# A change to a kernel

A Trainium2 kernel in Tile. Each change is traced through the code before it is run; then its result is given, and at the end why.

## The reference

~~~python
import numpy as np
import jax
import jax.numpy as jnp
def _softmax(x, axis=-1):
    return jax.nn.softmax(x, axis=axis)
def _gelu(x):
    return jax.nn.gelu(x, approximate=True)
def _silu(x):
    return jax.nn.silu(x)
def _sigmoid(x):
    return jax.nn.sigmoid(x)
def _layernorm(x, axis=-1, eps=1e-5):
    m = jnp.mean(x, axis=axis, keepdims=True)
    v = jnp.var(x, axis=axis, keepdims=True)
    return (x - m) / jnp.sqrt(v + eps)
def _scatter_add(tgt, idx, src, axis=0):
    return tgt.at[idx].add(src)
def _segment_sum(src, seg, n):
    return jax.ops.segment_sum(src, seg, n)
kernel_name = 'mk_adj_resnorm_d2_adj_512_0f5a5e'
def setup_inputs(seed: int = 0):
    np.random.seed(seed)
    _w = jnp.asarray
    def _rec_inputs():
        import jax
        import jax.numpy as jnp
        _gk = jax.random.key(seed)
        x = -0.0002928 + 1 * jax.random.normal(jax.random.fold_in(_gk, 1), (2708, 512), jnp.float32)
        _a = jax.random.bernoulli(jax.random.fold_in(_gk, 2), 0.00295421, (2708, 2708))
        _a = jnp.logical_or(_a, jnp.eye(2708, dtype=bool))
        _af = _a.astype(jnp.float32)
        _af = _af * jax.random.uniform(jax.random.fold_in(_gk, 3), (2708, 2708), jnp.float32, 0.05, 1)
        adj = _af
        return x, adj
    x, adj = _rec_inputs()
    def _L0_gnn_setup():
        import jax, jax.numpy as jnp
        import numpy as np
        N = 8192
        DIN = 512
        DOUT = 512
        key = jax.random.key(seed)
        k1, k2, k3 = jax.random.split(key, 3)
        x = jax.random.normal(k1, (N, DIN), dtype=jnp.float32)
        adj = jax.random.uniform(k2, (N, N), dtype=jnp.float32)
        W = jax.random.normal(k3, (DIN, DOUT), dtype=jnp.float32) * (1.0 / np.sqrt(DIN))
        b = jnp.zeros((DOUT,), dtype=jnp.float32)
        return {'x': x, 'adj': adj, 'W': W, 'b': b}
    _L0_gnn_all = _L0_gnn_setup()
    _L0_gnn_in = {k: v for k, v in _L0_gnn_all.items() if k in ('W', 'b', )}
    del _L0_gnn_all
    def _L1_gnn_setup():
        import jax, jax.numpy as jnp
        import numpy as np
        N = 4096
        D = 512
        H = 4
        NEG = -10000000000.0
        ALPHA = 0.3
        key = jax.random.key(seed)
        ks = jax.random.split(key, 8)
        nodes = jax.random.normal(ks[0], (N, D), dtype=jnp.float32)
        adj = (jax.random.uniform(ks[1], (N, N)) < 0.01).astype(jnp.float32)
        adj = jnp.maximum(adj, jnp.eye(N, dtype=jnp.float32))
        s = 0.05
        W_node = jax.random.normal(ks[2], (D, D), dtype=jnp.float32) * s
        b_node = jnp.zeros((D,), dtype=jnp.float32)
        K = jax.random.normal(ks[3], (H, D, D), dtype=jnp.float32) * s
        A_self = jax.random.normal(ks[4], (H, D), dtype=jnp.float32) * s
        A_neigh = jax.random.normal(ks[5], (H, D), dtype=jnp.float32) * s
        return {'nodes': nodes, 'adj': adj, 'W_node': W_node, 'b_node': b_node, 'K': K, 'A_self': A_self, 'A_neigh': A_neigh, 'num_heads': H}
    _L1_gnn_all = _L1_gnn_setup()
    _L1_gnn_in = {k: v for k, v in _L1_gnn_all.items() if k in ('W_node', 'b_node', 'K', 'A_self', 'A_neigh', )}
    del _L1_gnn_all
    return {
        "x": x,
        "adj": adj,
        "L0_gnn_W": _L0_gnn_in["W"],
        "L0_gnn_b": _L0_gnn_in["b"],
        "L1_gnn_W_node": _L1_gnn_in["W_node"],
        "L1_gnn_b_node": _L1_gnn_in["b_node"],
        "L1_gnn_K": _L1_gnn_in["K"],
        "L1_gnn_A_self": _L1_gnn_in["A_self"],
        "L1_gnn_A_neigh": _L1_gnn_in["A_neigh"],
    }
def reference(x, adj, L0_gnn_W, L0_gnn_b, L1_gnn_W_node, L1_gnn_b_node, L1_gnn_K, L1_gnn_A_self, L1_gnn_A_neigh):
    import jax
    import jax.numpy as jnp
    def _L0_gnn_ref(x, adj, W, b):
        import jax, jax.numpy as jnp
        import numpy as np
        N = 8192
        DIN = 512
        DOUT = 512
        rowsum = adj.sum(axis=1)
        d_inv_sqrt = jnp.where(rowsum > 0, rowsum ** (-0.5), 0.0)
        normalized_adj = d_inv_sqrt[:, None] * adj * d_inv_sqrt[None, :]
        support = normalized_adj @ x
        out = support @ W + b
        return jax.nn.relu(out)
    def _L1_gnn_ref(nodes, adj, W_node, b_node, K, A_self, A_neigh, num_heads):
        import jax, jax.numpy as jnp
        import numpy as np
        N = 4096
        D = 512
        H = 4
        NEG = -10000000000.0
        ALPHA = 0.3
        x = nodes @ W_node + b_node
        feats = jnp.einsum('nd,hdf->hnf', x, K)
        s = jnp.einsum('hnf,hf->hn', feats, A_self) + jnp.einsum('hnf,hf->hn', feats, A_neigh)
        s = jnp.where(s > 0, s, ALPHA * s)
        logits = s[:, :, None] + NEG * (1.0 - adj)[None]
        attn = jax.nn.softmax(logits, axis=-1)
        out = jnp.einsum('hij,hjf->hif', attn, feats)
        out = jnp.mean(out, axis=0)
        return jax.nn.relu(out)
    x = _layernorm(x + _L0_gnn_ref(x, adj, L0_gnn_W, L0_gnn_b), axis=-1)
    x = _layernorm(x + _L1_gnn_ref(x, adj, L1_gnn_W_node, L1_gnn_b_node, L1_gnn_K, L1_gnn_A_self, L1_gnn_A_neigh, 4), axis=-1)
    return x
~~~

## The kernel

This version passes the check below. Parts that the changes do not touch are left out, as marked.

~~~python
from contextlib import ExitStack
import concourse.bass as bass
import concourse.tile as tile
from concourse import mybir
from concourse.ap import dram_disjoint_views
from concourse.masks import make_identity
from concourse._compat import with_exitstack
F32 = mybir.dt.float32
I32 = mybir.dt.int32
U32 = mybir.dt.uint32
BF16 = mybir.dt.bfloat16
AF = mybir.ActivationFunctionType
ALU = mybir.AluOpType
AX = mybir.AxisListType
P = 128
TINY = 1.1754943508222875e-38
EPS = 1e-5
NEG = -10000000000.0
GAP = -200.0
CAP = 128
EARLY = 17
NLATE = 5
DIRECT = 2
FOUND = 7
# ... lines 25 to 36 left out
):
    nc = tc.nc
    N, D = x.shape
    H = K.shape[0]
    ND = D // P
    NB = -(-N // P)
    T = 3
    CUT = [0, 7 * P, 14 * P, N]
    NL = T + 1
    NR = N // P + 2 + NLATE
    NS = N // P
    GROUPS = [0, 4, 12, NB]
    def rows(ib):
        return min(P, N - ib * P)
    def parts(ib):
        pr, r0 = rows(ib), ib * P
        cut = pr // 16 * 16
        return [(lo, hi, r0) for lo, hi in ((0, cut), (cut, pr)) if lo < hi]
    def load(t, src, ib, queue=None):
        for lo, hi, r0 in parts(ib):
            (queue or nc.sync).dma_start(out=t[lo:hi], in_=src[r0 + lo : r0 + hi, :])
    def store(dst, t, ib, queue=None):
        for lo, hi, r0 in parts(ib):
            (queue or nc.sync).dma_start(out=dst[r0 + lo : r0 + hi, :], in_=t[lo:hi])
    in_order = ExitStack()
    in_order.enter_context(tc.manual_schedule())
    const = ctx.enter_context(tc.tile_pool(name="const", bufs=1))
    small = ctx.enter_context(tc.tile_pool(name="small", bufs=4))
    dram = ctx.enter_context(tc.tile_pool(name="dram", bufs=1, space=bass.MemoryType.DRAM))
    m_sb = const.tile([P, ND, D], F32, name="m_sb")
    b_3 = const.tile([T, D], BF16, name="b_3")
    c_3 = const.tile([T, D], BF16, name="c_3")
    v_d = dram.tile([N, D], F32, name="v_d")
    u_d = dram.tile([N, D], F32, name="u_d")
    h_d = dram.tile([N // P * P, D], F32, name="h_d")
    out_views = dram_disjoint_views(out, NLATE + 1)
    ident = const.tile([P, P], F32, name="ident")
    make_identity(nc, ident)
    half_neg = const.tile([P, 8], F32, name="half_neg")
    nc.gpsimd.memset(half_neg, -0.5)
    ones = const.tile([P, 1], F32, name="ones")
    nc.gpsimd.memset(ones, 1.0)
    sums = const.tile([P, NB], F32, name="sums")
    dinv = const.tile([P, NB], F32, name="dinv")
    aii = const.tile([P, NB], F32, name="aii")
    vals = const.tile([P, NB, T, 8], F32, name="vals")
    ats = const.tile([P, NB, T, 8], U32, name="ats")
    cols = const.tile([P, NB, T, FOUND], U32, name="cols")
    scaled = const.tile([P, NB, T, FOUND], F32, name="scaled")
    self_d = const.tile([P, NB], F32, name="self_d")
    flag = const.tile([P, NB], F32, name="flag")
    idx = const.tile([P, NB], U32, name="idx")
    bad = const.tile([P, 2 * NB + 3], F32, name="bad")
    tot = const.tile([P, NR], F32, name="tot")
    nms = const.tile([P, NR], F32, name="nms")
    sqs = const.tile([P, NR], F32, name="sqs")
    rss = const.tile([P, NR], F32, name="rss")
    nbs = const.tile([P, NR], F32, name="nbs")
    bad_i = const.tile([1, 1], I32, name="bad_i")
# ... lines 96 to 111 left out
    before = const.tile([P, P], BF16, name="before")
    every = const.tile([P, P], BF16, name="every")
    place = const.tile([P, P], F32, name="place")
    place_1 = const.tile([P, P, 16], BF16, name="place_1")
    third = const.tile([P, T, 1], F32, name="third")
    count_1 = const.tile([P, 1, FOUND], F32, name="count_1")
    own_row = const.tile([P, NB], F32, name="own_row")
    packed = const.tile([P, NB, T, FOUND - DIRECT, 6], BF16, name="packed")
    about = const.tile([P, NB, 5], BF16, name="about")
# ... lines 121 to 123 left out
    )
    small_numbers = {"allow_small_or_imprecise_dtypes": True}
    nc.gpsimd.iota(place, pattern=[[1, P]], base=0, channel_multiplier=0, **small_numbers)
    nc.gpsimd.iota(place_1, pattern=[[1, P], [0, 16]], base=1, channel_multiplier=0, **small_numbers)
# ... lines 128 to 142 left out
    p_acc = main.enter_context(tc.tile_pool(name="p_acc", bufs=3, space=bass.MemoryType.PSUM))
    p_po = main.enter_context(tc.tile_pool(name="p_po", bufs=2, space=bass.MemoryType.PSUM))
    p_one = main.enter_context(tc.tile_pool(name="p_one", bufs=1, space=bass.MemoryType.PSUM))
    hE = main.enter_context(tc.tile_pool(name="hE", bufs=1))
    NE = 8
    h_early = hE.tile([P, NE, D], F32, name="h_early")
    read = ExitStack()
    SLOTS = 9
    apool = read.enter_context(tc.tile_pool(name="apool", bufs=1))
    def turn(src, pr, copy):
        ps = p_one.tile([P, ND, P], F32, name="tp")
        for f in range(ND):
            nc.tensor.transpose(ps[:, f, :pr], src[:pr, f * P : (f + 1) * P], ident[:pr, :pr])
        sT = turned.tile([P, ND, P], F32, name="sT", bufs=2)
        copy(sT[:, :, :pr], ps[:, :, :pr])
        return sT
    def times(sT, pr, wt, row_3=None, po=None):
        if po is None:
            po = p_po.tile([P, D], F32, name="po")
        if row_3 is not None:
            start_from(po, pr, row_3)
        for f in range(ND):
            nc.tensor.matmul(
                po[:pr], sT[:, f, :pr], wt[:, f, :], start=(f == 0 and row_3 is None), stop=(f == ND - 1)
            )
        return po
    def stir(n):
        ps = p_po.tile([P, D], F32, name="po")
        for _ in range(n):
            nc.tensor.transpose(ps[:, :P], ident, ident)
    def pieces(dst, src):
        left = wpool.tile([T, D], F32, name="left_3", bufs=1)
        piece = wpool.tile([T, D], BF16, name="piece_3", bufs=1)
        nc.vector.tensor_copy(left, src[:T])
        for k in range(T):
            nc.vector.tensor_copy(piece, left)
            if k == 0:
                nc.vector.tensor_scalar(dst, piece, ident[:T, 0:1], None, op0=ALU.mult)
            else:
                nc.vector.scalar_tensor_tensor(dst, piece, ident[:T, k : k + 1], dst, op0=ALU.mult, op1=ALU.add)
            if k < T - 1:
                nc.vector.tensor_sub(left, left, piece)
    def start_from(ps, pr, row_3):
        nc.tensor.matmul(ps[:pr], every[:T, :pr], row_3, start=True, stop=False)
    def root(dst, src, own=None):
        pr, w = src.shape[0], src.shape[1]
        if own is not None:
            nc.gpsimd.tensor_tensor(src, src, own, op=ALU.add)
        pos = small.tile([P, 2], F32, name="pos")[:pr, :w]
        nc.gpsimd.tensor_scalar(pos, src, 0.0, None, op0=ALU.is_gt)
        nc.gpsimd.tensor_scalar(dst, src, TINY, None, op0=ALU.max)
        nc.gpsimd.tensor_tensor(dst, dst, half_neg[:pr, :w], op=ALU.pow)
        nc.gpsimd.tensor_tensor(dst, dst, pos, op=ALU.mult)
    blocks_a = {}
    scanned = [0]
    n_loaded = [0]
    slot = [0]
    def next_slot(shape):
        t = apool.tile([P, N], F32, name=f"a{slot[0] % SLOTS}")
        slot[0] += 1
        if shape is not None:
            t = t[:, : ND * D].rearrange("p (c d) -> p c d", c=ND)
        return t
    def feed_at():
        return feed[0] - 1 if feed else NB
    def load_blocks():
        while n_loaded[0] < min(NB, scanned[0] + SLOTS, feed_at()):
            i = n_loaded[0]
            blocks_a[i] = next_slot(None)
            load(blocks_a[i], adj, i)
            n_loaded[0] += 1
    def sum_rows(ib):
        pr = rows(ib)
        nc.scalar.activation(junk_b[:pr], blocks_a[ib][:pr], AF.Copy, accum_out=sums[:pr, ib : ib + 1])
    def under_0(ib):
        pr = rows(ib)
        nc.scalar.activation(
            junk_b[:pr], blocks_a[ib][:pr], AF.Relu, scale=-1.0, accum_out=bad[:pr, NB + ib : NB + ib + 1]
        )
    def diagonal(ib):
        pr = rows(ib)
        sub = blocks_a[ib][:pr, ib * P : ib * P + pr]
        nc.gpsimd.affine_select(
            out=sub, in_=sub, compare_op=ALU.not_equal, fill=0.0, base=0, pattern=[[1, pr]], channel_multiplier=-1
        )
    def find(ib, t):
        pr = rows(ib)
        part = blocks_a[ib][:pr, CUT[t] : CUT[t + 1]]
        nc.vector.max(out=vals[:pr, ib, t, :], in_=part)
        nc.vector.max_index(out=ats[:pr, ib, t, :], in_max=vals[:pr, ib, t, :], in_values=part)
    REST = FOUND - DIRECT
    places, bases, lists = {}, {}, {}
    def pack_1(lo, hi):
        n = hi - lo
        V = vals[:, lo:hi]
        m = search.tile([P, n, T, FOUND], F32, name="m")
        nc.vector.tensor_scalar(m, V[:, :, :, :FOUND], 0.0, None, op0=ALU.is_gt)
        cnt = search.tile([P, n, T], F32, name="cnt")
        nc.vector.tensor_reduce(cnt, m, axis=AX.X, op=ALU.add)
        c4 = search.tile([P, n, T], F32, name="c4")
        nc.vector.tensor_scalar(c4, cnt, 4.0, 0.0, op0=ALU.subtract, op1=ALU.max)
        nc.vector.tensor_scalar(cnt, cnt, float(DIRECT), 0.0, op0=ALU.subtract, op1=ALU.max)
        cb = search.tile([P, n, NL], BF16, name="cb")
# ... lines 246 to 248 left out
        ps = p_po.tile([P, D], F32, name="po")
# ... lines 250 to 253 left out
    def pack_2(lo, hi):
# ... lines 255 to 266 left out
        qr = search.tile([P, n, T, REST, 2], U32, name="qr")
# ... lines 268 to 271 left out
        V = scaled[:, lo:hi, :, DIRECT:]
        left = search.tile([P, n, T, REST], F32, name="left")
# ... lines 274 to 277 left out
    def pack_3(lo, hi):
        n = hi - lo
        base, m, c4 = bases.pop(lo)
        e16 = places[lo] = search.tile([P, n, 16], BF16, name="places", bufs=3)
# ... lines 282 to 290 left out
        off = search.tile([P, n, T], F32, name="off")
# ... lines 292 to 301 left out
        most = search.tile([P, n], F32, name="most")
        nc.vector.tensor_reduce(most, e, axis=AX.XY, op=ALU.max)
        nc.vector.tensor_scalar(most, most, float(P), None, op0=ALU.is_gt)
        eighth = search.tile([P, n], F32, name="eighth")
# ... lines 306 to 309 left out
    def hot(ib):
        lo = max(g for g in GROUPS if g <= ib)
        h_t = hots[ib] = search.tile([P, P, 16], BF16, name="hot", bufs=2)
        e = places[lo][:, ib - lo, :].unsqueeze(1).to_broadcast([P, P, 16])
        nc.vector.tensor_tensor(h_t, place_1, e, op=ALU.is_equal)
    def enlist(ib):
        ls = sheets[ib] = p_one.tile([P, D], F32, name="ls")
# ... lines 317 to 328 left out
    def listed(ib):
        t = search.tile([P, NL, 6], F32, name="sheet", bufs=6)
        nc.vector.tensor_copy(t, sheets.pop(ib)[:, : NL * 6].rearrange("p (n c) -> p n c", c=6))
        col = search.tile([P, NL], U32, name="l_col", bufs=6)
        val = search.tile([P, NL], F32, name="l_val", bufs=6)
        nc.vector.scalar_tensor_tensor(col, t[:, :, 1], float(P), t[:, :, 2], op0=ALU.mult, op1=ALU.add)
        nc.vector.tensor_reduce(val, t[:, :, 3:], axis=AX.X, op=ALU.add)
        lists[ib] = t[:, :, 0], col, val
    finds = [(ib, t) for ib in range(NB) for t in range(T)]
    def search_next():
        ib, t = finds.pop(0)
        find(ib, t)
        if t == T - 1:
            under_0(ib)
            scanned[0] = ib + 1
            load_blocks()
    def group(lo):
        hi = GROUPS[GROUPS.index(lo) + 1]
        pack_1(lo, hi)
        pack_2(lo, hi)
        pack_3(lo, hi)
        if hi == NB:
            nc.vector.memset(flag[: N - full, NS:], 1.0)
    def search_for(i):
        load_blocks()
        while i not in blocks_a:
            search_next()
    search = main.enter_context(tc.tile_pool(name="search", bufs=1, side="right"))
    s_pool = main.enter_context(tc.tile_pool(name="s_pool", bufs=1, side="right"))
    lists_p = search
    junk_b = search.tile([P, N], BF16, name="junk_b")
    setup = ExitStack()
    wpool = setup.enter_context(tc.tile_pool(name="wpool", bufs=1, side="right"))
    turned = wpool
    b_col = wpool.tile([P, ND], F32, name="b_col")
    w_sb = wpool.tile([P, ND, D], F32, name="w_sb")
# ... lines 365 to 368 left out
    def m_load(k):
        if k == 0:
            nc.sync.dma_start(out=w_node, in_=W_node.rearrange("(c p) e -> p c e", p=P))
            nc.sync.dma_start(out=km, in_=K[0].rearrange("(c p) e -> p c e", p=P))
            nc.sync.dma_start(out=b_col, in_=b_node.rearrange("(e p) -> p e", p=P))
        else:
            nc.gpsimd.dma_start(out=km, in_=K[k].rearrange("(c p) e -> p c e", p=P), accum_op=ALU.add)
    def turn_weight(e):
        ps = p_po.tile([P, D], F32, name="po")
        for d in range(ND):
            nc.tensor.transpose(ps[:, d * P : (d + 1) * P], w_node[:, d, e * P : (e + 1) * P], ident)
        nc.scalar.activation(wT[:, e, :], ps, AF.Copy, scale=1.0 / H)
    def weights(d):
        ps = p_po.tile([P, D], F32, name="po")
        for e in range(ND):
            nc.tensor.matmul(ps, wT[:, e, d * P : (d + 1) * P], km[:, e, :], start=(e == 0), stop=(e == ND - 1))
        nc.scalar.copy(m_sb[:, d, :], ps)
    b_e = []
    def bias_1():
        ps = p_po.tile([P, D], F32, name="po")
        for e in range(ND):
            nc.tensor.matmul(ps[:T], b_e[e], km[:, e, :], start=(e == 0), stop=(e == ND - 1))
        c_row = wpool.tile([T, D], F32, name="c_row")
        nc.scalar.copy(c_row, ps[:T])
        return c_row
    def b_columns():
        for e in range(ND):
            t = wpool.tile([P, T], F32, name="b_e", bufs=ND)
            nc.gpsimd.tensor_scalar(t, ident[:, :T], 0.0, 1.0 / H, op0=ALU.mult, op1=ALU.add)
            nc.gpsimd.tensor_scalar(t, t, b_col[:, e : e + 1], None, op0=ALU.mult)
            b_e.append(t)
    def load_x(i):
        xs[i] = wpool.tile([P, D], F32, name="x", bufs=6)
        load(xs[i], x, i)
# ... lines 403 to 408 left out
    def value(i):
        pr = rows(i)
        vt = wpool.tile([P, D], F32, name="vt", bufs=3)
        nc.scalar.activation(vt[:pr], pos_w.pop(i)[:pr], AF.Copy, scale=dinv[:pr, i : i + 1])
        store(v_d, vt, i, nc.gpsimd if i < NB - 3 else nc.sync)
        if i == 0:
            nc.gpsimd.dma_start(out=u_d[full:N, :], in_=vt[: N - full])
    M_AT = (3, 7, 10, 13)
    b_row = wpool.tile([T, D], F32, name="b_row")
# ... lines 418 to 422 left out
    for i in range(NB):
# ... lines 424 to 430 left out
        pos_w[i] = times(xT.pop(i), pr, w_sb, po=p_acc.tile([P, D], F32, name="acc"))
# ... lines 432 to 443 left out
        elif i == NB - 1:
            pieces(c_3, c_row)
        for _ in range(2 if i else 1):
            if finds[0][0] <= i and len(finds) > 3 * (NB - 12):
                search_next()
        if i == 11:
            group(0)
        elif i in (13, 14):
            hot(i - 13)
        elif i in (15, 16):
            enlist(i - 15)
            listed(i - 15)
        elif i == NB - 2:
            group(GROUPS[1])
    value(NB - 1)
    for d in range(ND):
        weights(d)
    for _ in range(4):
        search_next()
    setup.close()
    pool2 = main.enter_context(tc.tile_pool(name="pool2", bufs=1, side="right"))
    turned = pool2
    gs, ss, own, acc = {}, {}, {}, {}
    h_of = {}
    CHUNKS = [("d", t, r) if r < DIRECT else ("l", t) for t in range(T) for r in range(DIRECT + 1)] + [("l", T)]
    def reach(t):
        return CUT[t + 1] if t < T else N
    def fetch(t, pr, ap, src):
        nc.gpsimd.indirect_dma_start(
            out=t[:pr], out_offset=None, in_=src, in_offset=bass.IndirectOffsetOnAxis(ap=ap, axis=0)
        )
    ring = [0]
    def row_space():
        ring[0] += 1
        if late is not None and ring[0] % 2:
            return late.tile([P, D], F32, name="g2", bufs=12)
        return pool2.tile([P, D], F32, name="g", bufs=12)
    def fetch_chunk(ib, c):
        kind, t = CHUNKS[c][:2]
        g = gs[ib, c] = row_space()
        if kind == "d":
            pr = rows(ib)
            fetch(g, pr, cols[:pr, ib, t, CHUNKS[c][2] : CHUNKS[c][2] + 1], v_d[: reach(t), :])
        else:
            fetch(g, P, lists[ib][1][:, t : t + 1], v_d[: reach(t), :])
    def small_matrix(ib, c):
        kind, t = CHUNKS[c][:2]
        pr = rows(ib)
        s = ss[ib, c] = s_pool.tile([P, P], F32, name="s", bufs=12)
        if kind == "d":
# ... lines 494 to 496 left out
            )
        else:
            row, _, val = lists[ib]
            nc.vector.tensor_scalar(
                s[:, :pr], place[:, :pr], row[:, t : t + 1], val[:, t : t + 1], op0=ALU.is_equal, op1=ALU.mult
            )
    def add_chunk(ib, c):
        pr = rows(ib)
        if c == 0:
            acc[ib] = p_acc.tile([P, D], F32, name="acc")
            if bias_on_pe(ib):
                start_from(acc[ib], pr, b_3)
        k = pr if CHUNKS[c][0] == "d" else P
        nc.tensor.matmul(
            acc[ib][:pr],
            ss.pop((ib, c))[:k, :pr],
            gs.pop((ib, c))[:k],
            start=(c == 0 and not bias_on_pe(ib)),
            stop=(c == len(CHUNKS) - 1),
        )
    def load_own(ib):
        if ib < NS:
            vs = pool2.tile([P, D], F32, name="vs", bufs=2)
            xr = pool2.tile([P, D], F32, name="xr", bufs=2)
            load(vs, v_d, ib)
            load(xr, x, ib)
            own[ib] = vs, xr
    def bias_on_pe(ib):
        return ib < 9
    def own_term(ib):
        pr = rows(ib)
        vs = own[ib][0]
        if not bias_on_pe(ib):
            nc.vector.scalar_tensor_tensor(
                vs[:pr], vs[:pr], self_d[:pr, ib : ib + 1], b_bc[:pr], op0=ALU.mult, op1=ALU.add
            )
    def norm_1(n, pr, t, ac, vs, xr):
        if bias_on_pe(n):
            nc.vector.scalar_tensor_tensor(
                vs[:pr], vs[:pr], self_d[:pr, n : n + 1], ac[:pr], op0=ALU.mult, op1=ALU.add
            )
        else:
            nc.vector.tensor_add(vs[:pr], ac[:pr], vs[:pr])
        nc.vector.scalar_tensor_tensor(
            t[:pr], vs[:pr], 0.0, xr[:pr], op0=ALU.max, op1=ALU.add, accum_out=tot[:pr, n : n + 1]
        )
        spread(n, pr, t, xr)
    def spread(n, pr, t, junk):
        s = slice(n, n + 1)
        nc.scalar.activation(nms[:pr, s], tot[:pr, s], AF.Copy, scale=-1.0 / D)
        nc.scalar.activation(junk[:pr], t[:pr], AF.Square, bias=nms[:pr, s], accum_out=sqs[:pr, s])
        nc.scalar.activation(sqs[:pr, s], sqs[:pr, s], AF.Copy, scale=1.0 / D, bias=EPS)
    def norm_2(lo, hi, pr):
        s = slice(lo, hi)
        nc.gpsimd.tensor_tensor(rss[:pr, s], sqs[:pr, s], half_neg[:pr, : hi - lo], op=ALU.pow)
        if hi - lo > 1:
            nc.gpsimd.tensor_tensor(nbs[:pr, s], nms[:pr, s], rss[:pr, s], op=ALU.mult)
        else:
            nc.scalar.activation(nbs[:pr, s], nms[:pr, s], AF.Copy, scale=rss[:pr, s])
    def norm_3(n, pr, t):
        nc.scalar.activation(
            t[:pr], t[:pr], AF.Identity, bias=nbs[:pr, n : n + 1], scale=rss[:pr, n : n + 1]
        )
    def norm_v(n, pr, t):
        nc.vector.tensor_scalar(
            t[:pr], t[:pr], rss[:pr, n : n + 1], nbs[:pr, n : n + 1], op0=ALU.mult, op1=ALU.add
        )
    def space(ib):
        if ib not in h_of:
            h_of[ib] = h_early[:, ib, :] if ib < NE else h_late[:, ib - NE, :]
        return h_of[ib]
    hTs = {}
    def turn_h(ib):
        hTs[ib] = turn(space(ib), P if ib == L else rows(ib), nc.scalar.copy)
    def u_rows(ib):
        pr = P if ib == L else rows(ib)
        ut = dl["u"] if ib == L else pool2.tile([P, D], F32, name="ut", bufs=2)
        if searching[0]:
            po = times(hTs.pop(ib), pr, m_sb, c_3)
            nc.scalar.copy(ut[:pr], po[:pr])
        else:
            po = times(hTs.pop(ib), pr, m_sb)
            nc.vector.tensor_add(ut[:pr], po[:pr], c_bc[:pr])
        if ib == L:
            put(ut, u_d[:, :], dl["put"][:, NLATE:])
        elif L in u_done:
            put(ut, u_d[:, :], dl["own"][:, ib : ib + 1])
        else:
            store(u_d, ut, ib)
        u_done.add(ib)
    L = NS
    dl = {}
    def col():
        return search.tile([P, NB], F32, name="col", bufs=8)
    searching = [True]
    u_done = set()
    def largest():
        best, nxt, sel, lower, dif = (col() for _ in range(5))
        j = dl["j"] = search.tile([P, NB], F32, name="largest")
        nc.vector.tensor_copy(best, vals[:, :, 0, 0])
        nc.vector.tensor_copy(nxt, vals[:, :, 0, 1])
        nc.vector.tensor_copy(j, cols[:, :, 0, 0])
        for t in range(1, T + 1):
            other = vals[:, :, t, 0] if t < T else aii
            at_t = cols[:, :, t, 0] if t < T else own_row
            nc.vector.tensor_tensor(sel, other, best, op=ALU.is_gt)
            nc.vector.tensor_tensor(lower, other, best, op=ALU.min)
            nc.vector.tensor_max(nxt, nxt, lower)
            if t < T:
                nc.vector.tensor_max(nxt, nxt, vals[:, :, t, 1])
            nc.vector.tensor_max(best, best, other)
            nc.vector.tensor_tensor(dif, at_t, j, op=ALU.subtract)
            nc.vector.tensor_mul(dif, dif, sel)
            nc.vector.tensor_add(j, j, dif)
        nc.vector.tensor_copy(idx, j)
        nc.vector.tensor_scalar(best, best, 1.0, -NEG, op0=ALU.subtract, op1=ALU.mult)
        nc.vector.tensor_scalar(nxt, nxt, 1.0, -NEG, op0=ALU.subtract, op1=ALU.mult)
        nc.vector.tensor_sub(nxt, nxt, best)
        nc.vector.tensor_scalar(bad[:, : NB - 1], nxt[:, : NB - 1], GAP, None, op0=ALU.is_ge)
        pr = rows(NB - 1)
        nc.vector.tensor_scalar(bad[:pr, NB - 1 : NB], nxt[:pr, NB - 1 :], GAP, None, op0=ALU.is_ge)
    def rank_1():
        qr = search.tile([P, NB, 2], U32, name="qr_l")
        nc.vector.tensor_scalar(qr[:, :, 0], idx, 7, None, op0=ALU.logical_shift_right)
        nc.vector.tensor_scalar(qr[:, :, 1], idx, P - 1, None, op0=ALU.bitwise_and)
        nc.vector.tensor_copy(about[:, :, 2:4], qr)
        kind = dl["kind"] = search.tile([P, 2, NB], BF16, name="kind")
        is_late, free = col(), col()
        nc.vector.tensor_copy(kind[:, 0, :], flag)
        nc.vector.tensor_scalar(is_late, dl["j"], float(EARLY * P), None, op0=ALU.is_ge)
        nc.vector.tensor_scalar(free, flag, -1.0, 1.0, op0=ALU.mult, op1=ALU.add)
        nc.vector.tensor_mul(kind[:, 1, :], is_late, free)
    def rank_1b():
        ps = dl["ps"] = p_po.tile([P, D], F32, name="po")
        both = dl["kind"].rearrange("p a b -> p (a b)")
        nc.tensor.matmul(ps[:, : 2 * NB], before, both, start=True, stop=True)
        nc.tensor.matmul(ps[:, 3 * NB : 5 * NB], every, both, start=True, stop=True)
    PAD = 16
    def rank_2():
        ps = dl["ps"]
        runs = [late.tile([P, 2, PAD + NB], F32, name=f"run{n}") for n in range(2)]
# ... lines 638 to 642 left out
        shift = 1
        while shift < NB:
            a, t = runs[n], runs[1 - n]
            nc.vector.tensor_add(t[:, :, PAD:], a[:, :, PAD:], a[:, :, PAD - shift : PAD - shift + NB])
            shift *= 2
            n = 1 - n
        incl = runs[n]
        for a, cap in ((0, CAP), (1, NLATE * P)):
            at = 2 * NB + a
            nc.vector.tensor_scalar(bad[:, at : at + 1], incl[:, a, PAD + NB - 1 :], float(cap), None, op0=ALU.is_gt)
        rank = search.tile([P, 2, NB], F32, name="rank")
# ... lines 654 to 659 left out
        nc.vector.tensor_scalar(seg, rank[:, 1, :], float(P), None, op0=ALU.is_gt)
        for k in range(2, NLATE):
            nc.vector.scalar_tensor_tensor(seg, rank[:, 1, :], float(k * P), seg, op0=ALU.is_gt, op1=ALU.add)
        lane = col()
        nc.vector.scalar_tensor_tensor(lane, seg, float(-P), rank[:, 1, :], op0=ALU.mult, op1=ALU.add)
        rank_b = dl["rank"] = search.tile([P, 2, 16], BF16, name="rank_b")
        nc.vector.memset(rank_b, 0.0)
        nc.vector.tensor_add(rank_b.rearrange("p a b -> p (a b)")[:, :NB], lane, rank[:, 0, :])
        which = late.tile([P, NB, NLATE + 1], BF16, name="which")
        for k in range(NLATE):
            nc.vector.scalar_tensor_tensor(
                which[:, :, k], seg, float(k), dl["kind"][:, 1, :], op0=ALU.is_equal, op1=ALU.mult
            )
        nc.vector.tensor_copy(which[:, :, NLATE], dl["kind"][:, 0, :])
        told = dl["told"] = late.tile([P, NB, NLATE + 1, 5], BF16, name="told")
        shape = [P, NB, NLATE + 1, 5]
        nc.vector.tensor_tensor(
            told,
# ... lines 678 to 681 left out
    def rank_3():
        dl["hot"] = []
        for a in range(2):
            h_t = search.tile([P, P, 16], BF16, name="hot", bufs=2)
            e = dl["rank"][:, a, :].unsqueeze(1).to_broadcast([P, P, 16])
            nc.vector.tensor_tensor(h_t, place_1, e, op=ALU.is_equal)
            dl["hot"].append(h_t)
    def rank_3b():
        dl["ls"] = p_one.tile([P, D], F32, name="ls")
        for ib in range(NB):
            nc.tensor.matmul(
                dl["ls"][:, : (NLATE + 1) * 5],
                dl["hot"][ib // 16][:, :, ib % 16],
                dl["told"][:, ib, :, :].rearrange("p a b -> p (a b)"),
                start=(ib == 0),
                stop=(ib == NB - 1),
                skip_group_check=True,
            )
    def rank_4():
        K = NLATE + 1
        t = search.tile([P, K, 5], F32, name="l_sheet")
        nc.vector.tensor_copy(t, dl["ls"][:, : K * 5].rearrange("p (k c) -> p k c", c=5))
        row, other = col()[:, :K], col()[:, :K]
        to_read = search.tile([P, K], U32, name="to_read")
        to_put = search.tile([P, K], U32, name="to_put")
        top_l = search.tile([P, K], U32, name="top_l")
        put_own = search.tile([P, NB], U32, name="put_own")
# ... lines 709 to 714 left out
        nc.vector.scalar_tensor_tensor(put_own, flag, float(N), own_row, op0=ALU.mult, op1=ALU.add)
        dl.update(read=to_read, put=to_put, top=top_l, own=put_own)
        at = slice(2 * NB + 2, 2 * NB + 3)
        nc.vector.tensor_reduce(bad[:, at], aii, axis=AX.X, op=ALU.min)
        nc.vector.tensor_scalar(bad[:, at], bad[:, at], 0.0, None, op0=ALU.is_lt)
    def listed_a():
        dl["a"] = late.tile([P, N], F32, name="l_a")
        fetch(dl["a"], P, dl["read"][:, NLATE:], adj[:, :])
        dl["x"] = late.tile([P, D], F32, name="l_x")
        fetch(dl["x"], P, dl["read"][:, NLATE:], x[:, :])
    def listed_sum():
        s2 = dl["s2"] = late.tile([P, 1], F32, name="l_s")
        nc.scalar.activation(junk_b, dl["a"], AF.Copy, accum_out=s2)
    def listed_root():
        dl["d"] = late.tile([P, 1], F32, name="l_d")
        root(dl["d"], dl["s2"])
    def listed_v(jb):
        if jb < NB:
            t = dl["v", jb] = late.tile([P, D], F32, name="l_v", bufs=6)
            load(t, v_d, jb)
    def listed_turn(jb):
        kr = rows(jb)
        ps = p_po.tile([P, D], F32, name="po")[:, :P]
        nc.tensor.transpose(ps[:kr, :], dl["a"][:, jb * P : jb * P + kr], ident)
        t = dl["t", jb] = late.tile([P, P], F32, name="l_t", bufs=4)
        nc.scalar.copy(t[:kr], ps[:kr, :])
        dl.setdefault("turned", []).append(jb)
    def listed_product(jb):
        kr = rows(jb)
        if jb == 0:
            dl["acc"] = p_one.tile([P, D], F32, name="acc_l")
        nc.tensor.matmul(
            dl["acc"], dl.pop(("t", jb))[:kr], dl.pop(("v", jb))[:kr], start=(jb == 0), stop=(jb == NB - 1)
        )
        listed_v(jb + 6)
        if jb == NB - 1:
            listed_norm()
    def listed_norm():
        t = h_of[L] = late.tile([P, D], F32, name="l_h")
        dl["u"] = late.tile([P, D], F32, name="l_u")
        nc.vector.scalar_tensor_tensor(t, dl["acc"], dl["d"], b_bc, op0=ALU.mult, op1=ALU.add)
        nc.vector.scalar_tensor_tensor(
            t, t, 0.0, dl["x"], op0=ALU.max, op1=ALU.add, accum_out=tot[:, L : L + 1]
        )
        spread(L, P, t, dl["x"])
    def put(t, dst, rows_at):
        nc.gpsimd.indirect_dma_start(
            out=dst,
            out_offset=bass.IndirectOffsetOnAxis(ap=rows_at, axis=0),
            in_=t,
            in_offset=None,
            bounds_check=N - 1,
            oob_is_err=False,
        )
    ys = {}
    def y_fetch(n):
        ys[n] = row_space()
        nc.gpsimd.indirect_dma_start(
            out=ys[n],
            out_offset=None,
            in_=u_d[: EARLY * P, :],
            in_offset=bass.IndirectOffsetOnAxis(ap=idx[:, n : n + 1], axis=0),
            bounds_check=EARLY * P - 1,
            oob_is_err=False,
        )
    def y_1(n):
        t = h_of[n]
        nc.vector.scalar_tensor_tensor(t, ys[n], 0.0, t, op0=ALU.max, op1=ALU.add, accum_out=tot[:, n : n + 1])
        spread(n, P, t, ys.pop(n))
    def y_3(n):
        (norm_3 if n % 2 else norm_v)(n, P, h_of[n])
    GROUP = 3
    early_y = []
    for n in range(NS + GROUP + 4):
        piece = []
        if n < NS:
            piece.append(lambda n=n: y_fetch(n))
        k = n - 3
        if 0 <= k < NS:
            piece.append(lambda k=k: y_1(k))
        k = n - 5
        if k >= 0 and k % GROUP == GROUP - 1 and k < NS:
            piece.append(lambda k=k: norm_2(k - GROUP + 1, k + 1, P))
        if k >= GROUP - 1:
            for q in range(k - GROUP + 1, k - GROUP + 2):
                if q < NS:
                    piece.append(lambda q=q: (y_3(q), store(out, h_of[q], q)))
        early_y.append(piece)
    late = h_late = b_bc = c_bc = None
    chunks = [(ib, c) for ib in range(NS) for c in range(len(CHUNKS))]
    C = len(CHUNKS)
    fetched, formed = [0], [0]
    def fetch_until(n):
        while fetched[0] < min(n, len(chunks)) and chunks[fetched[0]][0] in lists:
            fetch_chunk(*chunks[fetched[0]])
            fetched[0] += 1
    def form_until(n):
        while formed[0] < min(n, len(chunks)):
            small_matrix(*chunks[formed[0]])
            formed[0] += 1
    load_own(0)
    load_own(1)
    form_until(C)
    fetch_until(11)
    own_term(0)
    plan = {
        (0, 3): [largest, rank_1],
        (0, 9): [rank_1b],
# ... lines 823 to 825 left out
        (2, 2): [rank_4],
        (2, 6): [lambda: listed_a(), lambda: [listed_v(jb) for jb in range(6)]],
        (3, 2): [listed_sum],
        (3, 8): [listed_root],
    }
    hot_next = 2
    products_l = []
    waiting_h = []
    found_at = None
    for ib in range(NS):
        pr = rows(ib)
        listing = []
        for c in range(C):
            n = ib * C + c
            form_until(n + 11)
            fetch_until(n + 11 + (0 if late is None else min(11, ib - late_from)))
            add_chunk(ib, c)
            group_of = max(g for g in GROUPS if g <= hot_next)
            if (
                c in (0, 5)
                and hot_next < NS
                and hot_next <= ib + (2 if c == 0 else 4)
                and group_of in places
                and not (c == 5 and found_at is not None and ib == found_at + 1)
            ):
                listing.append(hot_next)
                hot(hot_next)
                hot_next += 1
            if c in (3, 8) and listing:
                enlist(listing[0])
            if c in (4, 9) and listing:
                listed(listing.pop(0))
            if finds and c in (1, 4, 7):
                search_next()
            if c == 2 and not finds and found_at is None:
                group(GROUPS[2])
                searching[0] = False
                found_at = ib
            if found_at is not None:
                for f in plan.pop((ib - found_at, c), []):
                    f()
            if c == 3 and ib:
                norm_2(ib - 1, ib, rows(ib - 1))
                norm_3(ib - 1, rows(ib - 1), space(ib - 1))
                store(h_d, space(ib - 1), ib - 1)
                waiting_h.append(ib - 1)
            if c == 8:
                for _ in range(2):
                    if waiting_h:
                        turn_h(waiting_h.pop(0))
            if c == 5:
                for k in sorted(hTs):
                    u_rows(k)
            if found_at == ib - 3 and c == 4:
                products_l = list(range(NB))
            if c % 2 and products_l:
                listed_turn(products_l.pop(0))
            elif len(dl.get("turned", [])) > (2 if products_l else 0):
                listed_product(dl["turned"].pop(0))
            if dl.get("at") == n - 2:
                norm_2(L, L + 1, P)
                norm_3(L, P, h_of[L])
                waiting_h.append(L)
            if L in h_of and "at" not in dl:
                dl["at"] = n
            if u_done >= set(range(EARLY)) | {L} and early_y and c > 0:
                dl.setdefault("y_from", (ib, c))
                for f in early_y.pop(0):
                    f()
        if not finds and late is None:
            read.close()
            late_from = ib
            late = main.enter_context(tc.tile_pool(name="late", bufs=1))
            h_late = late.tile([P, NS - NE, D], F32, name="h_late")
            b_bc = late.tile([P, D], F32, name="b_bc")
            nc.sync.dma_start(out=b_bc, in_=bass.AP(tensor=b.tensor, offset=b.offset, ap=[[0, P], [1, D]]))
            c_bc = late.tile([P, D], F32, name="c_bc")
            po = p_po.tile([P, D], F32, name="po")
            nc.tensor.matmul(po, every[:T], c_3, start=True, stop=True)
            nc.scalar.copy(c_bc, po)
        if 9 <= ib < 10 + NS - EARLY:
            store(u_d, space(ib - 9), ib - 10 + EARLY)
        if ib + 1 < NS:
            own_term(ib + 1)
        norm_1(ib, pr, space(ib), acc.pop(ib), *own.pop(ib))
        load_own(ib + 2)
    assert not finds and not plan and not products_l and "y_from" in dl and hot_next == NS
    ib = NS - 1
    norm_2(ib, ib + 1, P)
    norm_3(ib, P, space(ib))
    store(h_d, space(ib), ib)
    while waiting_h:
        turn_h(waiting_h.pop(0))
    for k in sorted(hTs):
        u_rows(k)
    turn_h(ib)
    u_rows(ib)
    while early_y:
        for f in early_y.pop(0):
            f()
    order = [L] + [L + 1 + k for k in range(NLATE)]
    for k in range(NLATE):
        h_of[L + 1 + k] = row_space()
        fetch(h_of[L + 1 + k], P, dl["read"][:, k : k + 1], h_d[:, :])
    for n in order:
        ys[n] = row_space()
        k = NLATE if n == L else n - L - 1
        fetch(ys[n], P, dl["top"][:, k : k + 1], u_d[:, :])
    bad1 = small.tile([P, 1], F32, name="bad1")
    nc.vector.tensor_reduce(bad1, bad, axis=AX.X, op=ALU.max)
    po = p_po.tile([P, D], F32, name="po")
    nc.tensor.matmul(po[:1, :1], bad1, ones, start=True, stop=True)
    nc.vector.tensor_copy(bad_i, po[:1, :1])
    half = (len(order) + 1) // 2
    for run in (order[:half], order[half:]):
        for n in run:
            y_1(n)
    for run in (order[:half], order[half:]):
        norm_2(run[0], run[-1] + 1, P)
        for n in run:
            y_3(n)
            k = NLATE if n == L else n - L - 1
            put(h_of[n], out_views[k], dl["put"][:, k : k + 1])
    main.close()
    in_order.close()
# ... lines 951 to 953 left out
def dense_layers(tc, x, adj, W, m_sb, b, every_3, c_3, ident, half_neg, out, NB, rows):
    nc = tc.nc
    N, D = x.shape
    ND = D // P
    with (
        tc.tile_pool(name="dense", bufs=1) as pool,
        tc.tile_pool(name="d_t", bufs=2, space=bass.MemoryType.PSUM) as d_t,
        tc.tile_pool(name="d_z", bufs=2, space=bass.MemoryType.PSUM) as d_z,
    ):
        v = pool.tile([P, NB, D], F32, name="dv")
        h = pool.tile([P, NB, D], F32, name="dh")
        dinv = pool.tile([P, NB], F32, name="dd")
        w_sb = pool.tile([P, ND, D], F32, name="dw")
        nc.sync.dma_start(out=w_sb, in_=W.rearrange("(c p) e -> p c e", p=P))
        b_bc = pool.tile([P, D], F32, name="db")
        nc.sync.dma_start(out=b_bc, in_=bass.AP(tensor=b.tensor, offset=b.offset, ap=[[0, P], [1, D]]))
        c_bc = pool.tile([P, D], F32, name="dc")
        ps = d_z.tile([P, D], F32, name="dz")
        nc.tensor.matmul(ps, every_3, c_3, start=True, stop=True)
        nc.vector.tensor_copy(c_bc, ps)
        def span(ib):
            return slice(ib * P, ib * P + rows(ib))
        def load_a(ib):
            a = pool.tile([P, N], F32, name="da")
            nc.sync.dma_start(out=a[: rows(ib)], in_=adj[span(ib), :])
            return a
        def load_x(ib):
            t = pool.tile([P, D], F32, name="dx")
            nc.sync.dma_start(out=t[: rows(ib)], in_=x[span(ib), :])
            return t
        def times(t, pr, wt):
            ps = d_z.tile([P, D], F32, name="dz")
            for f in range(ND):
                nc.tensor.transpose(ps[:, f * P : f * P + pr], t[:pr, f * P : (f + 1) * P], ident[:pr, :pr])
            tT = pool.tile([P, ND, P], F32, name="dtT")
            for f in range(ND):
                nc.vector.tensor_copy(tT[:, f, :pr], ps[:, f * P : f * P + pr])
            po = d_z.tile([P, D], F32, name="dz")
            for f in range(ND):
                nc.tensor.matmul(po[:pr], tT[:, f, :pr], wt[:, f, :], start=(f == 0), stop=(f == ND - 1))
            return po
        def product(a, pr, right):
            z = d_z.tile([P, D], F32, name="dz")
            for jb in range(NB):
                kr = rows(jb)
                ps = d_t.tile([P, P], F32, name="dt")
                nc.tensor.transpose(ps[:kr, :pr], a[:pr, jb * P : jb * P + kr], ident[:pr, :pr])
                eT = pool.tile([P, P], F32, name="eT", bufs=2)
                nc.scalar.copy(eT[:kr, :pr], ps[:kr, :pr])
                nc.tensor.matmul(z[:pr], eT[:kr, :pr], right[:kr, jb, :], start=(jb == 0), stop=(jb == NB - 1))
            return z
        def norm(t, pr, dst):
            st = pool.tile([P, 6], F32, name="dst")
            nc.vector.bn_stats(st[:pr], t[:pr])
            mv = pool.tile([P, 2], F32, name="dmv")
            nc.vector.bn_aggr(mv[:pr], st[:pr])
            rs = pool.tile([P, 1], F32, name="drs")
            nc.gpsimd.tensor_scalar(rs[:pr], mv[:pr, 1:2], EPS, None, op0=ALU.add)
            nc.gpsimd.tensor_tensor(rs[:pr], rs[:pr], half_neg[:pr, 0:1], op=ALU.pow)
            nc.vector.tensor_scalar(dst, t[:pr], mv[:pr, 0:1], rs[:pr], op0=ALU.subtract, op1=ALU.mult)
        for ib in range(NB):
            pr = rows(ib)
            a, t = load_a(ib), load_x(ib)
            d = dinv[:pr, ib : ib + 1]
            pos = pool.tile([P, 1], F32, name="dpos")
            nc.vector.tensor_reduce(d, a[:pr], axis=AX.X, op=ALU.add)
            nc.vector.tensor_scalar(pos[:pr], d, 0.0, None, op0=ALU.is_gt)
            nc.vector.tensor_scalar(d, d, TINY, None, op0=ALU.max)
            nc.gpsimd.tensor_tensor(d, d, half_neg[:pr, 0:1], op=ALU.pow)
            nc.vector.tensor_mul(d, d, pos[:pr])
            po = times(t, pr, w_sb)
            nc.vector.tensor_scalar(v[:pr, ib, :], po[:pr], d, None, op0=ALU.mult)
        for ib in range(NB):
# ... lines 1027 to 1029 left out
            t = pool.tile([P, D], F32, name="dy")
            nc.vector.scalar_tensor_tensor(
                t[:pr], z[:pr], dinv[:pr, ib : ib + 1], b_bc[:pr], op0=ALU.mult, op1=ALU.add
            )
            nc.vector.scalar_tensor_tensor(t[:pr], t[:pr], 0.0, xt[:pr], op0=ALU.max, op1=ALU.add)
            norm(t, pr, h[:pr, ib, :])
        for ib in range(NB):
# ... lines 1037 to 1039 left out
            mx = pool.tile([P, 1], F32, name="mx")
            nc.vector.tensor_reduce(mx[:pr], a[:pr], axis=AX.X, op=ALU.max)
            nc.vector.tensor_scalar(mx[:pr], mx[:pr], -1.0, None, op0=ALU.mult)
            es = pool.tile([P, 1], F32, name="es")
# ... lines 1044 to 1046 left out
            zs = pool.tile([P, D], F32, name="zs")
            nc.vector.tensor_copy(zs[:pr], z[:pr])
            po = times(zs, pr, m_sb)
            t = pool.tile([P, D], F32, name="dy")
            nc.vector.scalar_tensor_tensor(t[:pr], po[:pr], es[:pr], c_bc[:pr], op0=ALU.mult, op1=ALU.add)
            nc.vector.scalar_tensor_tensor(t[:pr], t[:pr], 0.0, h[:pr, ib, :], op0=ALU.max, op1=ALU.add)
            norm(t, pr, t[:pr])
            nc.sync.dma_start(out=out[span(ib), :], in_=t[:pr])
_INS = ["x", "adj", "L0_gnn_W", "L0_gnn_b", "L1_gnn_W_node", "L1_gnn_b_node", "L1_gnn_K"]
_OUTS = [((2708, 512), "float32")]
def kernel(**inputs):
# ... lines 1058 to 1064 left out
    for name in _INS:
        a = _np.ascontiguousarray(inputs[name])
        arrays[f"in_{name}_dram"] = a
        args.append(nc.dram_tensor(f"in_{name}_dram", a.shape, _mybir.dt.from_np(a.dtype), kind="ExternalInput").ap())
    for i, (shape, dtype) in enumerate(_OUTS):
        dt = _mybir.dt.from_np(_np.dtype(dtype))
        args.append(nc.dram_tensor(f"out_{i}_dram", shape, dt, kind="ExternalOutput").ap())
# ... lines 1072 to 1076 left out
~~~

## The check

Each version is built for the chip and then run in the instruction-level simulator with its race detector on. The run must end, and the outputs must be finite and agree with the reference within bounds. A version can fail by a data race, a semaphore race, a deadlock, NaN or inf, wrong values, a read of memory that it has not written, or a refusal by the build. The simulator fills memory that was never written with NaN and refuses most reads of bytes that still belong to an earlier tile. Tile gives a tile its slot at its first write; tiles of one tag take their slots in the order in which the code first writes them, while other ready work may be reordered; a deadlock over slots is found when the kernel is built.

## Change 1, to the kernel above

~~~diff
--- before.py
+++ after.py
@@ -68,6 +68,7 @@
     c_3 = const.tile([T, D], BF16, name="c_3")
     v_d = dram.tile([N, D], F32, name="v_d")
     u_d = dram.tile([N, D], F32, name="u_d")
+    u_e = dram.tile([EARLY * P, D], F32, name="u_e")
     h_d = dram.tile([N // P * P, D], F32, name="h_d")
     out_views = dram_disjoint_views(out, NLATE + 1)
     ident = const.tile([P, P], F32, name="ident")
@@ -578,11 +579,15 @@
             po = times(hTs.pop(ib), pr, m_sb)
             nc.vector.tensor_add(ut[:pr], po[:pr], c_bc[:pr])
         if ib == L:
-            put(ut, u_d[:, :], dl["put"][:, NLATE:])
+            later(3, lambda: put(ut, u_e[:, :], dl["put"][:, NLATE:], EARLY * P))
+            later(4, lambda: put(ut, u_d[:, :], dl["put"][:, NLATE:]))
+            later(4, lambda: dl.update(ready=True))
         elif L in u_done:
-            put(ut, u_d[:, :], dl["own"][:, ib : ib + 1])
+            later(4, lambda: put(ut, u_d[:, :], dl["own"][:, ib : ib + 1]))
         else:
             store(u_d, ut, ib)
+            if ib < EARLY:
+                store(u_e, ut, ib)
         u_done.add(ib)
     L = NS
     dl = {}
@@ -590,6 +595,15 @@
         return search.tile([P, NB], F32, name="col", bufs=8)
     searching = [True]
     u_done = set()
+    due = []
+    def later(chunks_on, f):
+        due.append([chunks_on, f])
+    def tick():
+        for d in list(due):
+            d[0] -= 1
+            if d[0] <= 0:
+                due.remove(d)
+                d[1]()
     def largest():
         best, nxt, sel, lower, dif = (col() for _ in range(5))
         j = dl["j"] = search.tile([P, NB], F32, name="largest")
@@ -757,13 +771,13 @@
             t, t, 0.0, dl["x"], op0=ALU.max, op1=ALU.add, accum_out=tot[:, L : L + 1]
         )
         spread(L, P, t, dl["x"])
-    def put(t, dst, rows_at):
+    def put(t, dst, rows_at, n=N):
         nc.gpsimd.indirect_dma_start(
             out=dst,
             out_offset=bass.IndirectOffsetOnAxis(ap=rows_at, axis=0),
             in_=t,
             in_offset=None,
-            bounds_check=N - 1,
+            bounds_check=n - 1,
             oob_is_err=False,
         )
     ys = {}
@@ -772,7 +786,7 @@
         nc.gpsimd.indirect_dma_start(
             out=ys[n],
             out_offset=None,
-            in_=u_d[: EARLY * P, :],
+            in_=u_e[:, :],
             in_offset=bass.IndirectOffsetOnAxis(ap=idx[:, n : n + 1], axis=0),
             bounds_check=EARLY * P - 1,
             oob_is_err=False,
@@ -780,26 +794,21 @@
     def y_1(n):
         t = h_of[n]
         nc.vector.scalar_tensor_tensor(t, ys[n], 0.0, t, op0=ALU.max, op1=ALU.add, accum_out=tot[:, n : n + 1])
-        spread(n, P, t, ys.pop(n))
+    def y_2(n):
+        spread(n, P, h_of[n], ys.pop(n))
     def y_3(n):
         (norm_3 if n % 2 else norm_v)(n, P, h_of[n])
     GROUP = 3
-    early_y = []
-    for n in range(NS + GROUP + 4):
-        piece = []
-        if n < NS:
-            piece.append(lambda n=n: y_fetch(n))
-        k = n - 3
-        if 0 <= k < NS:
-            piece.append(lambda k=k: y_1(k))
-        k = n - 5
-        if k >= 0 and k % GROUP == GROUP - 1 and k < NS:
-            piece.append(lambda k=k: norm_2(k - GROUP + 1, k + 1, P))
-        if k >= GROUP - 1:
-            for q in range(k - GROUP + 1, k - GROUP + 2):
-                if q < NS:
-                    piece.append(lambda q=q: (y_3(q), store(out, h_of[q], q)))
-        early_y.append(piece)
+    n_pieces = NS + 12
+    early_y = [[] for _ in range(n_pieces)]
+    for n in range(NS):
+        last = n // GROUP * GROUP + GROUP - 1
+        early_y[n].append(lambda n=n: y_fetch(n))
+        early_y[n + 4].append(lambda n=n: y_1(n))
+        early_y[n + 5].append(lambda n=n: y_2(n))
+        if n == last:
+            early_y[last + 7].append(lambda n=n: norm_2(n - GROUP + 1, n + 1, P))
+        early_y[last + 9 + n % GROUP].append(lambda n=n: (y_3(n), store(out, h_of[n], n)))
     late = h_late = b_bc = c_bc = None
     chunks = [(ib, c) for ib in range(NS) for c in range(len(CHUNKS))]
     C = len(CHUNKS)
@@ -888,10 +897,12 @@
                 waiting_h.append(L)
             if L in h_of and "at" not in dl:
                 dl["at"] = n
-            if u_done >= set(range(EARLY)) | {L} and early_y and c > 0:
-                dl.setdefault("y_from", (ib, c))
+            if "ready" in dl and u_done >= set(range(EARLY)) and "go" not in dl:
+                dl["go"] = n + 3
+            if n >= dl.get("go", n + 1) and early_y:
                 for f in early_y.pop(0):
                     f()
+            tick()
         if not finds and late is None:
             read.close()
             late_from = ib
@@ -909,17 +920,31 @@
             own_term(ib + 1)
         norm_1(ib, pr, space(ib), acc.pop(ib), *own.pop(ib))
         load_own(ib + 2)
-    assert not finds and not plan and not products_l and "y_from" in dl and hot_next == NS
+    assert not finds and not plan and not products_l and "ready" in dl and hot_next == NS
     ib = NS - 1
     norm_2(ib, ib + 1, P)
     norm_3(ib, P, space(ib))
     store(h_d, space(ib), ib)
+    while due:
+        tick()
+    for k in sorted(hTs):
+        u_rows(k)
     while waiting_h:
         turn_h(waiting_h.pop(0))
     for k in sorted(hTs):
         u_rows(k)
+    for _ in range(4):
+        for f in early_y.pop(0):
+            f()
     turn_h(ib)
+    while len(due) > 0:
+        tick()
+    for _ in range(3):
+        for f in early_y.pop(0):
+            f()
     u_rows(ib)
+    while due:
+        tick()
     while early_y:
         for f in early_y.pop(0):
             f()
@@ -940,6 +965,7 @@
     for run in (order[:half], order[half:]):
         for n in run:
             y_1(n)
+            y_2(n)
     for run in (order[:half], order[half:]):
         norm_2(run[0], run[-1] + 1, P)
         for n in run:
~~~

### Trace

1. The hunks in diff order.
- `u_e` is a new DRAM tile, `[EARLY * P, D]` = [2176, 512], in the pool `dram`.
- `u_rows`: the scatter of block L goes to `u_e` and `u_d`, both deferred; the `own` scatters are deferred; blocks below 17 are stored to both tensors.
- `due`, `later`, `tick`: a list of deferred Python calls.
- `put` takes the bound `n`; `y_fetch` reads `u_e`.
- `y_1` is split into `y_1` and `y_2`; `early_y` has 33 pieces with new offsets.
- Main loop: `dl["go"]` replaces `y_from`, and `tick()` ends each chunk.
- Tail: drains of `due` and 4 + 3 pieces before the last blocks.
- Final rows: `y_2(n)` follows `y_1(n)`.

2. Constants. N = 2708, NB = 22, NS = 21, L = 21, C = 10, so there are 210 chunks. Of 66 finds, the preparation loop leaves 30 and the four after it leave 26. At three per block, blocks 0 to 7 take 24 and block 8 takes the last two at c = 1 and 4. `late_from` is 8, and `found_at` is set at ib 9, c 2.

3. Is every `u_e` row written before the first fetch? The store sits only in the `else` branch, so a block below 17 that came after L would be missed. `products_l` is filled at ib 12, c 4. Turns run at c 5, 7, 9 (3), then five each in ib 13 to 15 (18), then ib 16 c 1, 3, 5, 7 (22). Products run 5, 5, 5 in ib 13 to 15, then c 0, 2, 4, 6, 8, 9 of ib 16 (21), and the last at ib 17, c 0. That calls `listed_norm`, and `dl["at"]` is 170. At n = 172 L joins `waiting_h`, at c 3 block 16 joins, and at c 8 both are turned. At ib 18, c 5, `for k in sorted(hTs)` gives 16 and then 21. Block 16 meets `L in u_done` as false and is stored to `u_e`. Blocks 0 to 15 come earlier. All 17 blocks, 2176 rows, are stored under that name.

4. Deferred calls of L. They are registered at n = 185 with counts 3, 4, 4. Ticks at 185, 186, 187 issue the scatter to `u_e`; the tick at 188 issues the scatter to `u_d` and sets `ready`. The `ready` test stands above `tick()`, so `go` is set at n = 189 to 192. The first `y_fetch` is traced at n = 192, after the stores and the scatter to `u_e`. Tile sees the writes and the read on one tile and makes the waits. The Trainium skill's DMA page says one queue does not order a DMA that reads what another wrote, so a completion wait is required; both go through tracked accesses of `u_e`, which supply it.

5. Bounds. `put(ut, u_e[:, :], ..., EARLY * P)` checks against 2175, the last row of `u_e`, with `oob_is_err=False`. `y_fetch` keeps the bound 2175 over a source of 2176 rows. Listed rows above 2175 are dropped in `u_e` but reach `u_d`, which the final fetches read with `dl["top"]`. How `rank_4` forms `put` and `top` is left out; it is unchanged. Both still address global rows.

6. Do the deferred lambdas capture wrong values? `ut` and `ib` are locals of that call of `u_rows`, so a later call does not alter them. `put` and `later` exist by the time of the first call. `dl["put"]` and `dl["own"]` come from `rank_4` at ib 11.

7. Slots of `ut` (bufs=2). Block 17 is made at ib 19, c 5 and scattered at c 8 (198); block 18 at ib 20, c 5 and scattered at c 8 (208). Block 19 is made in the tail and scattered by the second `while len(due) > 0`, before `u_rows(20)`. At most one `ut` waits on a deferred call, so no allocation waits for a release that comes after it in the code. `dl["u"]` has a slot of its own.

8. Order on `u_d`. The scatter of L (188) precedes the own scatters of 17 to 20 (198, 208, tail, tail), and all precede the final fetches. Rows the own scatters skip were filled by the stores at ib 9 to 13, which cover blocks 16 to 20. The tail rows 2688 to 2707 were written by `value(0)`. No `u_d` row is left unwritten.

9. Row slots: 12 `g` plus 12 `g2`. `fetch_until` reaches n + 22 at ib 19, capped at 210, so all chunks are fetched by n = 190. At n = 192, after `add_chunk`, 17 chunk rows are live. In piece p the order is `y_2(p-5)`, `y_1(p-4)`, `y_fetch(p)`, because items are appended by rising n; at most 5 `ys` are live. 17 + 5 = 22, and the chunk part falls. Even with strict rotation, fetch k needs chunk 186 + k released, while chunk 192 + k has been consumed. It fits.

10. Do the pieces overwrite `h_of[n]` too early? 18 pieces (0 to 17) run in the loop, n = 192 to 209. `y_1(13)` is the last there; block 13 was stored and turned long before. The tail first runs `u_rows(19)`, as block 19 was turned at ib 20, c 8. Pieces 18 to 21 then reach `y_1(17)`. `turn_h(20)` follows, then pieces 22 to 24 with `y_1(18)`, `y_1(19)`, `y_1(20)`. The last touches block 20 only after `store(h_d, space(ib), ib)` and its transpose. The margin is a single call, and it is on the right side.

11. Piece indices. For n = 20, `last` is 20: fetch 20, `y_1` 24, `y_2` 25, `norm_2` 27, `y_3` 31; the list has 33. Seven pops in the tail give 25 in all, so no pop meets an empty list. `y_2(last)` at last + 5 precedes `norm_2` at last + 7, and `y_3` starts at last + 9. `norm_2` writes three columns, within the 8 of `half_neg`.

12. Statistics columns. `y_1(n)` rewrites `tot[:, n]` and `y_2(n)` rewrites `nms`, `sqs`; the first-layer `norm_3(n)` is traced before. For n = 20 that is at the head of the tail. In-place reuse is ordered by tile dependencies.

13. `y_fetch` leaves rows with an index above 2175 unfilled, so they carry old slot contents. Is that a new hazard? Each slot used was a full 128-row chunk fetch of finite `v_d` rows, since only blocks below 21 are chunked. Those output rows are rewritten by the final `put`. Fetch 20 takes at most the slot of chunk 206 in rotation, also fully written.

14. Final rows: `y_1(n)` then `y_2(n)` restores the former pair, and `ys.pop(n)` happens once. The assertion asks for `ready`, set at n = 188; `plan` empties at ib 12, c 8. Nothing here changes an operand's engine or memory, and `dense_layers` is untouched.

15. Forecast. No fault was found. The riskiest new access is the fetch from `u_e`, which needs all 17 blocks stored there; the order 16 before 21 in `sorted(hTs)` with `store(u_e, ut, ib)` closes it. The next is `y_1(20)` after `turn_h(ib)`, closed by the count of 18 + 4 pieces. The version is expected to pass.

Verdict before the run: it passes the check (chance of passing: 88 in 100).

### Result

The version produced NaN or inf.

~~~text
NonfiniteError: u_e_70 has 1536 nan elements, 3.125% of the runs that the gather moves
~~~

## Trying a fix

The message says a gather from u_e moved three never-written rows: 1536 = 3 x 512, and 3.125% is 3 of 96 runs. The fetches wait for block numbers in `u_done`, but `elif L in u_done` marks a block done without writing `u_e`. Step 3 depends on `found_at` 9. A left-out call of `search_for(21)` likely forces 39 finds, because block 21 needs `scanned[0]` 13; 23 remain and `found_at` is 8. L then reaches `u_rows` at ib 17 beside block 15, and block 16 follows at ib 18. The filler stores for blocks 16 to 20 agree. The new `u_e` needs block 16's own scatter before chunk 188's fetch. With `go` 188, 22 loop pieces put `y_1(20)` before `turn_h(ib)`; that transpose must come first.

~~~diff
--- before.py
+++ after.py
@@ -584,4 +584,6 @@
             later(4, lambda: dl.update(ready=True))
         elif L in u_done:
+            if ib < EARLY:
+                later(3, lambda: put(ut, u_e[:, :], dl["own"][:, ib : ib + 1], EARLY * P))
             later(4, lambda: put(ut, u_d[:, :], dl["own"][:, ib : ib + 1]))
         else:
@@ -934,8 +936,8 @@
     for k in sorted(hTs):
         u_rows(k)
+    turn_h(ib)
     for _ in range(4):
         for f in early_y.pop(0):
             f()
-    turn_h(ib)
     while len(due) > 0:
         tick()
~~~

Three ticks place block 16's scatter at chunk 187, before the fetch at 188. Flagged rows keep L's earlier scatter; all others get their own values. At chunk 188, 21 chunk rows and one `ys` use 22 of 24 slots. The loop and tail pop 22 + 7 of 33 pieces. `hTs` is empty when `turn_h(ib)` moves up. The remaining risk is a left-out line that changes the inferred schedule. Chance of passing: 88 in 100.

The patched version passed the check.

The run confirms that both hunks together pass; it tested neither alone, and the patched version was not run on a chip. The patch cures the fault by writing the missing rows. It keeps the rest of the change and adds one scatter for block 16; the transpose of block 20 no longer follows the first four tail pieces. The call of `search_for(21)` remains a guess at left-out lines, marked "likely". That a block below 17 came after L is no guess: the added scatter runs for no other block, and the moved transpose writes nothing to `u_e`.

## Why change 1 failed

The deciding rule is the check's: memory never written is filled with NaN, so a row must be written before its gather. Before the change `y_fetch` read `u_d`, which the own scatter and the filler stores covered. A chip would gather stale DRAM bytes into rows of the output (not run).

The second fault falls under another rule: accesses of the same bytes of a tile, at least one of them a write, take effect in the order in which the code writes them, so a transpose traced after an in-place `y_1(20)` reads the changed block.

The trace in hindsight. Step 3 went wrong through step 2, which took 30 finds left after the preparation loop, reading only `len(finds) > 3 * (NB - 12)`. `min(NB, scanned[0] + SLOTS, feed_at())` with SLOTS 9 forbids loading block 21 before 13 are scanned, and `value(NB - 1)` likely needs its sum. So likely at most 27 were left, and the later schedule came one block earlier. Step 3 had named the danger, then closed it on `sorted(hTs)` with a one-block margin.

Step 4's start at 192 becomes 188, and step 8's own scatters begin at block 16. `ready` and the L scatter to `u_d`, put at 188 in steps 4, 8 and 14, come at 178. In step 9, 21 chunk rows are live at 188, but the peak stays 22 of 24. Step 11's 25 pops become 29 of 33, so its list still does not run empty. The same shift moves `rank_4` in step 6 to ib 10, the reach of n + 22 in step 9 to ib 18, and the emptying of `plan` in step 14 to ib 11. Step 1's store of every block below 17 to both tensors fails for block 16, and step 15 rests on steps 3 and 10.

Step 10 is false too. The loop runs 22 pieces (188 to 209), so `for _ in range(4)` runs pieces 22 to 25, with `y_1(20)` in piece 24. That is a second fault, wrong `u` rows (not run alone). The patched version puts `turn_h(ib)` before those pieces.

To carry over. When a change adds a second copy of a buffer, follow every branch that wrote the first, and do not dismiss a branch on a schedule count that rests on lines not read. Derive that count from every printed limit, including the loading limit on slots.
